# A change to a kernel

A Trainium2 kernel in raw Bass. Each change is traced through the code before it is run; then its result is given, and at the end why.

## The inputs

From the reference program:

~~~python
kernel_name = 'mk_gnn_ffn_d1_gnn_r16_f12fc8'
~~~

The reference program's inputs, by name, type and shape:

~~~text
x: float32 [6250, 256]
src: int32 [106250]
dst: int32 [106250]
edge_attr_4: float32 [106250, 4]
L0_gnn_mlp_w: float32 [5, 512, 256]
L0_gnn_mlp_b: float32 [5, 256]
L0_gnn_ew1: float32 [5, 1, 128]
L0_gnn_ew2: float32 [5, 3, 128]
L0_gnn_bn_g: float32 [5, 256]
L0_gnn_bn_b: float32 [5, 256]
L0_ffn_Wr: float32 [256, 8]
L0_ffn_W1s: float32 [256, 1024]
L0_ffn_b1s: float32 [1024]
L0_ffn_W2s: float32 [1024, 256]
L0_ffn_b2s: float32 [256]
L0_ffn_W1p: float32 [8, 256, 1024]
L0_ffn_b1p: float32 [8, 1024]
L0_ffn_W2p: float32 [8, 1024, 256]
L0_ffn_b2p: float32 [8, 256]
~~~

## The kernel

This version passes the check below. Parts that the changes do not touch are left out, as marked.

~~~python
from contextlib import ExitStack
import concourse.bass as bass
from concourse import mybir
F32 = mybir.dt.float32
BF16 = mybir.dt.bfloat16
I32 = mybir.dt.int32
ALU = mybir.AluOpType
ACT = mybir.ActivationFunctionType
AX_X = mybir.AxisListType.X
ds = bass.ds
P = 128
K = 4
R = 4
PARTS = 3
EPS = 1e-5
FAR = 1000000
# ... lines 17 to 22 stand in the diff
    E = src.shape[0]
    L = mlp_w.shape[0]
    X = wr.shape[1]
    F = w1s.shape[1]
    A = attr.shape[1]
    KD = D // P
    KF = F // P
    NT = -(-N // P)
    LAST = N - (NT - 1) * P
    NP = NT * P
    NC = -(-E // P)
    CB = -(-NC // P)
    COLS = CB * P
    FULLC = E // P
    REST = E - FULLC * P
    PAD_AT = -(-NC // K)
    MAXG = PAD_AT + R + 1
    HW = PARTS * D
    W0 = HW + 2
    AP3 = PARTS * A
    TB = 2
    TOK = TB * P
    EACH = -(-N // TOK)
    MAXB = 2 * N // TOK + X
    UN = 7
    US = NT // UN
    ND = 3 * UN
    NG = NT - ND
    FIRST_D = 1
    QT = 6
    NQ = -(-ND // QT)
    CELLS = P * NT * P
    ROOM = CELLS + P
    LOOK = LAGS * WIN
    WIN_MAX = min(E - (P - 1) * WIN - LOOK, E - P * EWIN) // P
    ROUNDS = (6, 10, WIN)
    assert NT == UN * US and US == 7 and WIN_MAX > 0
    assert KD == 2 and (PAD_AT + R) * K <= COLS and MAXG < 256 and REST > 0 and L >= 3
    assert (NT - 1) % 4 == 0 and NT * X <= 512
    rows0 = nc.dram_tensor("rows0", (NP, W0 // 2), I32).ap()
    rows = nc.dram_tensor("rows", (NP, HW), BF16).ap()
    attr_rows = nc.dram_tensor("attr_rows", (P, COLS * A), F32).ap()
    dense = nc.dram_tensor("dense", (ND * ROOM, 1), BF16).ap()
    expert_in = nc.dram_tensor("expert_in", ((MAXB + 1) * TOK, D), F32).ap()
    expert_out = nc.dram_tensor("expert_out", (MAXB * TOK, D), F32).ap()
    with ExitStack() as ctx:
        def sb(name, shape, dt=F32):
            return ctx.enter_context(nc.sbuf_tensor(name, shape, dt))
        def sem(name):
            return ctx.enter_context(nc.semaphore(name))
        bank = ctx.enter_context(nc.psum_tensor("bank", [P, 8, 512], F32))
        feat_t = sb("feat_t", [P, KD, NP])
        resid = sb("resid", [P, NT, D])
        ident = sb("ident", [P, P])
        iota_row = sb("iota_row", [P, P])
        iota_bf = sb("iota_bf", [P, P], BF16)
# ... lines 79 to 289 left out
                pe.wait_ge(placed, i - 3)
            of = {"dst": dst_f[:, b, :], "src": src_f[:, b, :], "attr": attr_in[:, b, :, a]}[what]
            pe.transpose(bank[:, i % 4, 0:P], of, ident[:]).then_inc(turned, 1)
        def place_edges(dve, i):
            what, b, a = TURNS[i]
            dve.wait_ge(turned, i + 1)
            col = slice(b * P, (b + 1) * P)
            to = {"dst": dst_col[:, col], "src": src_col[:, col], "attr": attr_col[:, col, a]}[what]
            dve.tensor_copy(to, bank[:, i % 4, 0:P]).then_inc(placed, 1)
        def loop(engine, n, body):
            body(0)
            with engine.Fori(1, n) as i:
                body(i)
        def wait_past(engine, what, value):
            if not isinstance(value, int) or value > 0:
                engine.wait_ge(what, value)
        def tile_stats(dve, a, b, done):
            assert a % 7 == b % 7 == 0
            with dve.Fori(a // 7, b // 7) as i:
                for u in range(7):
                    dve.bn_stats(tile(ln_stats, i * 7 + u), tile(resid, i * 7 + u)).then_inc(done, 1)
        def tile(ap, t):
            return ap[:, ds(t, 1), :].rearrange("p a s -> p (a s)")
        def nodes(t, n=1):
            return ds(t * P, n * P)
        def gated(engine):
            engine.sem_inc(gate, 1)
        class Norm:
            def __init__(self, name, banks, rows):
                self.banks = banks
                self.rows = rows
                self.slots = len(banks)
                self.ready = sem(name + "_ready")
                self.turned = sem(name + "_turned")
                self.placed = sem(name + "_placed")
            def normalise(self, act, t, s):
                act.wait_ge(self.turned, t + 1)
                gated(act)
                act.activation(self.rows[:, s, :], tile(resid, t), ACT.Identity, bias=ln_shift[:, ds(t, 1)],
                               scale=ln_rstd[:, ds(t, 1)]).then_inc(self.ready, 1)
            def turn(self, pe, t, s):
                pe.wait_ge(self.ready, t + 1)
                pe.wait_ge(self.placed, t + 1)
                for k in range(KD):
                    mm = pe.transpose(bank[:, self.banks[s], k * P:(k + 1) * P],
                                      self.rows[:, s, k * P:(k + 1) * P], ident[:])
                mm.then_inc(self.turned, 1)
            def place(self, dve, t, s):
                dve.wait_ge(self.turned, t + (self.slots + 1))
                dve.tensor_copy(feat_t[:, :, nodes(t)],
                                bank[:, self.banks[s], 0:D].rearrange("p (k n) -> p k n", k=KD))\
                    .then_inc(self.placed, 1)
        def tile_pairs(engine, body, rest=0):
            with engine.Fori(0, NT // 2) as i:
                for u in range(2):
# ... lines 345 to 352 stand in the diff
                        pool.wait_ge(dense_zero[i // QT], n)
                    else:
                        pool.wait_ge(scattered[i // QT], n * j)
                pool.indirect_dma_start(dense, bass.IndirectOffsetOnAxis(ap=scatter_at[:, i, j:j + 1], axis=0), times[:, i, j:j + 1], None,
                                        element_offset=i * ROOM).then_inc(scattered[i // QT], 16)
        def load_w1(sp, l):
            sp.dma_start(mix_w[:, 0:KD, :], mlp_w[ds(l, 1), 0:D, :].rearrange("a (k p) n -> p (a k) n", p=P)).then_inc(w1_in, 16)
        def load_w2(sp, l):
            with nc.allow_non_contiguous_dma(reason="the edge weights by features: 4 columns"):
                sp.dma_start(mix_w[:, KD:2 * KD, :], mlp_w[ds(l, 1), D:2 * D, :].rearrange("a (k p) n -> p (a k) n", p=P))\
                    .then_inc(w2_in, 16)
                sp.dma_start(edge_b[:, 0, A - 1:A], ew1[ds(l, 1), :, :].rearrange("a b p -> p (a b)")).then_inc(w2_in, 16)
                sp.dma_start(edge_b[:, 1, 0:A - 1], ew2[ds(l, 1), :, :].rearrange("a j p -> p (a j)")).then_inc(w2_in, 16)
        first_norm = Norm("norm", (5, 6), normed)
        COUNT_STEPS = -(-NC // (2 * CG))
        assert COUNT_STEPS >= NT
        with nc.Block() as block:
            @block.sync
            def _(sp):
                sp.wait_ge(padded, 2)
                for d, s in [*edge_parts(dst, dst_int, 1), *edge_parts(src, src_int, 1)]:
                    sp.dma_start(s, d).then_inc(edges_in, 16)
                sp.wait_ge(padded, 3)
                for d, s in edge_parts(attr, attr_in, A):
                    sp.dma_start(s, d).then_inc(attr_loaded, 16)
                sp.wait_ge(padded, 5)
                load_w2(sp, 0)
                load_w1(sp, 0)
                sp.wait_ge(zeros_ready, 2)
                sp.wait_ge(windows_in, 16 * 2 * ND)
                for i in range(ND):
                    sp.dma_start(dense[i * ROOM:i * ROOM + CELLS, :].rearrange("(p f) a -> p (f a)", p=P), zeros.bitcast(BF16))\
                        .then_inc(dense_zero[i // QT], 16)
                sp.wait_ge(edges_in, 16 * 6)
                sp.wait_ge(attr_loaded, 16 * 3)
                sp.wait_ge(w1_in, 16)
                sp.wait_ge(w2_in, 48)
                for part in range(2):
                    sp.wait_ge(x_in[part], 16 * len(list(x_runs(part))))
            @block.gpsimd
            def _(pool):
                pool.memset(ident[:], 0.0).then_inc(pre_p, 1)
                pool.wait_ge(pre_p, 1)
                pool.affine_select(out=ident[:], in_=ident[:], compare_op=ALU.not_equal, fill=1.0, base=0,
                                   pattern=[[-1, P]], channel_multiplier=1).then_inc(consts, 1)
                imp = dict(allow_small_or_imprecise_dtypes=True)
                pool.iota(iota_row[:], [[1, P]], 0, 0, **imp).then_inc(consts, 1)
                pool.iota(iota_bf[:], [[1, P]], 0, 0, **imp).then_inc(consts, 1)
                pool.iota(dense_of(neg_base[:]), [[-3 * P, UN], [-P, 3]], -FIRST_D * P, 0, **imp).then_inc(consts, 1)
                pool.iota(gathered_of(neg_base[:])[:, 1:UN, :], [[-4 * P, UN - 1], [-P, 4]], -(ND + 4) * P, 0, **imp)\
                    .then_inc(consts, 1)
                pool.iota(neg_base[:, 2:7:2], [[-P, 3]], -(ND + 1) * P, 0, **imp).then_inc(consts, 1)
                pool.memset(neg_base[:, 0:1], 0.0).then_inc(consts, 1)
                pool.iota(neg_d[:], [[-P, ND]], -FIRST_D * P, 0, **imp).then_inc(consts, 1)
                pool.iota(mask_at, [[40, 3], [12, 3]], 0, -1, **imp).then_inc(consts, 1)
# ... lines 408 to 417 left out
                for j in range(ROUNDS[0]):
                    scatter_round(pool, j)
            @block.vector
            def _(dve):
# ... lines 422 to 523 left out
                dve.sem_inc(first_norm.placed, 2)
# ... lines 525 to 581 left out
            def _(pe):
# ... lines 583 to 589 left out
                pe.sem_inc(counted, 2)
                pe.sem_inc(first_norm.turned, 2)
# ... lines 592 to 619 left out
        row0_lo = sem("row0_lo")
# ... lines 621 to 632 left out
        NPAIR = NT // 2 + 1
# ... lines 634 to 639 left out
        with nc.Block() as block:
            @block.sync
            def _(sp):
# ... lines 643 to 650 left out
                for u in range(UN):
                    sp.wait_ge(row0_lo, (u * US + US + 1) // 2)
# ... lines 653 to 663 left out
            def _(dve):
# ... lines 665 to 668 left out
                def rest(p):
                    if p >= 4:
                        dve.wait_ge(row0_lo, p - 3)
# ... lines 672 to 678 left out
                def low(p):
                    w = pair_width(p)
                    dve.wait_ge(row0_mid, p + 1)
                    dve.tensor_tensor(low_parts[:, p * 2:p * 2 + w, :], row0_room[:, p % 4, 0:w, :],
                                      high_parts[:, p * 2:p * 2 + w, D:2 * D], ALU.subtract).then_inc(row0_lo, 1)
                rest(0)
                rest(1)
                for p in range(NPAIR):
                    if p + 2 < NPAIR:
# ... lines 688 to 734 left out
                link(dve.tensor_tensor(g_two, g_two, g_use, ALU.mult))
                link(dve.tensor_tensor(g_start, g_start, g_two, ALU.add))
                link(dve.tensor_tensor(g_start, g_start, g_some, ALU.mult))
                link(dve.tensor_tensor(g_n, g_n, g_use, ALU.subtract))
                link(dve.tensor_scalar(g_n, g_n, 1.0, None, ALU.max))
                link(dve.tensor_tensor(by_three(d_at), later(g_first), by_three(d_from), ALU.subtract))
                link(dve.tensor_scalar(d_at, d_at, float(PAD_AT), None, ALU.add))
                link(dve.tensor_tensor(d_at, d_at, light[:], ALU.mult))
                link(dve.tensor_tensor(d_at, d_at, d_from, ALU.add))
                link(dve.tensor_tensor(d_n, d_last, d_from, ALU.subtract))
                link(dve.tensor_scalar(d_n, d_n, 1.0, None, ALU.add))
                link(dve.tensor_tensor(d_n, d_n, heavy, ALU.mult))
                link(dve.tensor_tensor(d_n, d_n, light[:], ALU.add))
                link(dve.tensor_tensor(by_three(base_m[:]), by_three(neg_d[:]), later(g_neg), ALU.subtract))
                link(dve.tensor_tensor(base_m[:], base_m[:], heavy, ALU.mult))
                link(dve.tensor_tensor(by_three(base_m[:]), by_three(base_m[:]), later(g_neg), ALU.add))
                dve.tensor_reduce(total[:, 0:1], g_n, AX_X, ALU.add)
                link(dve.tensor_reduce(total[:, 1:2], d_n, AX_X, ALU.add))
                link(dve.tensor_tensor(total[:, 0:1], total[:, 0:1], total[:, 1:2], ALU.add))
                link(dve.tensor_scalar(total[:, 1:2], total[:, 0:1], -1.0, -float(NG), ALU.mult, ALU.add))
                link(dve.tensor_copy(total_i[:, 0:1], total[:, 1:2]))
                link(dve.tensor_scalar(total_i[:, 1:2], total_i[:, 0:1], R - 1, None, ALU.bitwise_and))
                link(dve.tensor_copy(total[:, 2:3], total_i[:, 1:2]))
                link(dve.tensor_tensor(g_n[:, NG - 1:NG], g_n[:, NG - 1:NG], total[:, 2:3], ALU.add))
                link(dve.tensor_tensor(total[:, 3:4], total[:, 2:3], total[:, 1:2], ALU.subtract))
                dve.tensor_scalar(plan_h[:, NG + ND:NG + ND + 1], total[0:1, 3:4], 1.0 / R, None, ALU.mult)
                link(dve.memset(g_last[:, NG - 1:NG], float(PAD_AT)))
                link(dve.scalar_tensor_tensor(g_start, g_n, 256.0, g_start, ALU.mult, ALU.add))
                link(dve.tensor_scalar(g_start, g_start, float(PAD_AT), None, ALU.add))
                link(dve.scalar_tensor_tensor(g_start, g_last, 65536.0, g_start, ALU.mult, ALU.add))
                link(dve.scalar_tensor_tensor(d_at, d_n, 256.0, d_at, ALU.mult, ALU.add))
                link(dve.scalar_tensor_tensor(d_at, heavy, 65536.0, d_at, ALU.mult, ALU.add))
                dve.tensor_copy(plan_h[:, 0:NG], g_start[0:1, :])
                dve.tensor_copy(plan_h[:, NG:NG + ND], d_at[0:1, :])
            @block.scalar
            def _(act):
                def high(p):
                    act.wait_ge(row0_made, p + 1)
                    for u in range(pair_width(p)):
                        t = p * 2 + u
                        last = act.activation(high_parts[:, t, 0:D], bank[:, ROW0_BANKS[p % 4], u * D:(u + 1) * D], ACT.Copy,
                                              scale=dinv[:, t:t + 1])
                    last.then_inc(row0_hi, 1)
                def middle(p):
                    w = pair_width(p)
                    act.wait_ge(row0_rest, p + 1)
                    act.activation(high_parts[:, p * 2:p * 2 + w, D:2 * D], row0_room[:, p % 4, 0:w, :], ACT.Copy)\
                        .then_inc(row0_mid, 1)
                high(0)
                high(1)
                for p in range(NPAIR):
                    middle(p)
                    if p + 2 < NPAIR:
                        high(p + 2)
                act.wait_ge(edge_0_made, 1)
                for h in range(2):
# ... lines 791 to 798 stand in the diff
                for p in range(NPAIR):
                    if p >= 4:
                        pe.wait_ge(row0_rest, p - 3)
                    for u in range(pair_width(p)):
                        t = p * 2 + u
                        for k in range(KD):
                            mm = pe.matmul(bank[:, ROW0_BANKS[p % 4], u * D:(u + 1) * D], feat_t[:, k, t * P:(t + 1) * P],
                                           mix_w[:, KD + k, :], start=k == 0, stop=k == KD - 1)
                    mm.then_inc(row0_made, 1)
                for i in range(2 * CB, len(TURNS)):
                    turn_edges(pe, i)
                pe.wait_ge(placed, len(TURNS))
                for a in range(A):
                    k = 0 if a == A - 1 else 1
                    mm = pe.matmul(bank[:, a // 2, a % 2 * D:(a % 2 + 1) * D], edge_b[:, k, a:a + 1].to_broadcast([P, P]),
                                   mix_w[:, KD + k, :], start=True, stop=True)
                mm.then_inc(edge_0_made, 1)
        room = [0]
        def graph(n):
            room[0] += n
            assert room[0] <= 3 * SET + 1024
            return sets[:, room[0] - n:room[0]]
        GW = W0 + AP3 + 2
        assert NT * D // 2 == graph(NT * D // 2).shape[1]
        GOT0 = R * K * GW // 2
        GOT = R * K * HW // 2
        ring = graph(max(GOT, GOT0))
        got0 = ring[:, 0:GOT0].bitcast(BF16).rearrange("p (j d) -> p j d", d=GW)
        got0_words = ring[:, 0:GOT0].bitcast(I32).rearrange("p (j d) -> p j d", d=GW // 2)
        got = ring[:, 0:GOT].bitcast(BF16).rearrange("p (j d) -> p j d", d=HW)
        row_rest = ring[:, 0:4 * 2 * D].rearrange("p (s t d) -> p s t d", s=4, t=2)
        EDGE_ROWS = 10 * AP3
        NBLOCK = 3 * UN
        edge_rows = ring[:, 4 * 2 * D:4 * 2 * D + (NBLOCK - 1) * EDGE_ROWS + P]
        edge_left = ring[:, 4 * 2 * D + NBLOCK * P:4 * 2 * D + NBLOCK * P + 3 * NT * A]
        assert 4 * 2 * D + NBLOCK * P + 3 * NT * A <= GOT
        hot_room = row_out[:, :, :, :].rearrange("p a b d -> p (a b d)").bitcast(BF16)
        got_flat = ring[:, 0:GOT].bitcast(BF16)
        got0_flat = ring[:, 0:GOT0].bitcast(BF16)
        hot_flat, hot_2_flat = (hot_room[:, n * R * K * P:(n + 1) * R * K * P] for n in range(2))
        hot, hot_2 = (hot_room[:, n * R * K * P:(n + 1) * R * K * P].rearrange("p (j n) -> p j n", n=P) for n in range(2))
        DENSE_AT = 2 * COLS
        EDGE_T_AT = DENSE_AT + NT * P // 2
        dense_in_sb = arena[:, DENSE_AT:EDGE_T_AT].bitcast(BF16)
        edge_t = arena[:, EDGE_T_AT:EDGE_T_AT + NBLOCK * P // 2].bitcast(BF16)
        edge_low = arena[:, EDGE_T_AT + NBLOCK * P // 2:EDGE_T_AT + NBLOCK * P // 2 + D // 2].bitcast(BF16)
        assert EDGE_T_AT + NBLOCK * P // 2 + D // 2 <= arena.shape[1]
        normed_flat = normed[:, :, :].rearrange("p a d -> p (a d)")
        edge_r = normed_flat[:, 0:D]
        edge_high = normed_flat[:, D:D + D // 2].bitcast(BF16)
        edge_mid = normed_flat[:, D + D // 2:2 * D].bitcast(BF16)
        DENSE_PARTS = (0, 12, 24, 36, NT)
        MIX = (3, 6)
        ROW_BANKS = (4, 5, 6, 3)
        BATCHES = ((0, 4), (4, 3))
# ... lines 854 to 880 left out
        LG = 4
        NL = EWIN // LG
        HALF_W = EWIN // 2
        assert EWIN % LG == 0 and HALF_W * NT <= 512
        edge_dst = by_tile(work(EW).bitcast(I32))
        edge_src = by_tile(work(EW).bitcast(I32))
        edge_attr = work(EW * A).rearrange("p (i j a) -> p i j a", j=EWIN, a=A)
        edge_off = by_tile(work(EW))
        edge_lo = work(EW // 2).bitcast(BF16)
        edge_hi = by_tile(work(EW // 2).bitcast(BF16))
        edge_at = by_tile(work(EW // 2).bitcast(BF16))
        spread = work(2 * LG * P // 2).bitcast(BF16).rearrange("p (s n) -> p s n", s=2)
        picked_flat = work(EWIN * NT)
        picked_e = picked_flat.rearrange("p (j h) -> p j h", h=NT)
        edge_three = picked_flat[:, 0:ND * A].rearrange("p (i a) -> p i a", a=A)
        edge_hi_i = by_tile(work(EW).bitcast(I32))
        scale_e = work(EWIN)
        attr_e = work(2 * EWIN * A).rearrange("p (s j a) -> p s j a", s=2, a=A)
        attr_p = work(EWIN * AP3 // 2).bitcast(BF16).rearrange("p (j a) -> p j a", a=AP3)
        dinv_p = work((PARTS * NT + 1) // 2).bitcast(BF16)[:, 0:PARTS * NT].rearrange("p (n t) -> p n t", n=PARTS)
        dinv_r = work(NT)
        ident_b = work(P // 2).bitcast(BF16)
        lane = work(1)
        edge_hot = hot_room[:, 0:EWIN * P].rearrange("p (j n) -> p j n", n=P)
        hi_hot = hot_room[:, EWIN * P:EWIN * (P + NT)].rearrange("p (j h) -> p j h", h=NT)
        def look_bank(i, h):
            return bank[:, (2, 6)[i % 2] + h, 0:HALF_W * NT]
        edge_w_set = sem("edge_w_set")
        edge_made = sem("edge_made")
        edge_v_set = sem("edge_v_set")
        edge_rows_set = sem("edge_rows_set")
        edge_turned = sem("edge_turned")
        edge_t_set = sem("edge_t_set")
        index_ready = sem("index_ready")
        gathered = [sem(f"gathered{r}") for r in range(R)]
        landed = sem("landed")
        hot_in = sem("hot_in")
        lanes_in = sem("lanes_in")
        attr_v = sem("attr_v")
        dense_in = [sem(f"dense_in{part}") for part in range(4)]
        dense_used = sem("dense_used")
        edge_steps = sem("edge_steps")
        take_v = sem("take_v")
        x_back = [sem(f"x_back{i}") for i in range(2)]
        pad_zero = sem("pad_zero")
        group_done = sem("group_done")
        rows_hi = sem("rows_hi")
        rows_mid = sem("rows_mid")
        rows_lo = sem("rows_lo")
        sum_done = sem("sum_done")
        sum_taken = sem("sum_taken")
        sum_turned = sem("sum_turned")
        sum_placed = sem("sum_placed")
        mixed = sem("mixed")
        mix_kept = sem("mix_kept")
        relu_done = sem("relu_done")
        attr_in_ring = sem("attr_in_ring")
        edge_win = sem("edge_win")
        edge_set = sem("edge_set")
        spread_in = sem("spread_in")
        spread_taken = sem("spread_taken")
        spread_far = sem("spread_far")
        spread_used = sem("spread_used")
        picked_v = sem("picked_v")
        edge_parts_in = sem("edge_parts_in")
        edge_summed = sem("edge_summed")
        stats_v = sem("stats_v")
        var_ready = sem("var_ready")
        std_ready = sem("std_ready")
        stats2_v = sem("stats2_v")
        coeffs = sem("coeffs")
        coeffs2 = sem("coeffs2")
        applied = sem("applied")
        row_turned = sem("row_turned")
        row_taken = sem("row_taken")
        rows_stored = sem("rows_stored")
        ROW_STORES = sum(2 * len(runs) for _, runs in store_steps())
        def placed(engine, kind, a, b, slot):
            return nc.Fori(a, b, engines=bass.OrderedEngineSet([engine.engine]), head_slot={kind: slot})
        def in_layers(engine, body):
            body(0, True, False)
            with engine.Fori(1, L - 1) as l:
                body(l, False, False)
            body(L - 1, False, True)
        def counter(engine, name):
            r = engine.alloc_register(name)
            engine.reg_mov(r, 0)
            return r
        MAX_ALL = L * NT * MAXG
        FILL = 8 * P
        WORD = 1 << 24
        slots_zero = sem("slots_zero")
        with nc.Block() as block:
            @block.sync
            def _(sp):
                quad = counter(sp, "sp_quad")
                steps_h = sp.value_load(plan_h[:, NG + ND:NG + ND + 1], min_val=1, max_val=NT * MAXG)
                def layer(l, first, final):
                    if not final:
                        if not first:
                            sp.wait_ge(edge_made, l)
                            gated(sp)
                        load_w2(sp, l + 1)
                    with placed(sp, mybir.EngineType.SP, 0, steps_h, 0):
                        now = sp.snap(quad, min_val=0, max_val=MAX_ALL)
                        for r in range(R):
                            sp.wait_ge(gathered[r], now * (16 * K) + 16 * K)
                            if not first:
                                gated(sp)
                                sp.wait_ge(hot_in, now * R + (r + 1))
                                gated(sp)
                            sp.sem_inc(landed, 1)
                        sp.reg_add(quad, quad, 1)
                    if final:
                        sp.wait_ge(sum_done, l * NT + (NT - 1))
                        sp.wait_ge(pad_zero, 1)
                        for part in range(2):
                            for to, rows_of in x_runs(part):
                                sp.dma_start(to, rows_of).then_inc(x_back[part], 16)
                        return
                    sp.wait_ge(mixed, (l + 1) * NBATCH)
                    gated(sp)
                    load_w1(sp, l + 1)
                    for slots_done, runs in store_steps():
                        sp.wait_ge(rows_lo, l * NPAIR + (slots_done + 1) // 2 + 4)
                        gated(sp)
                        for slots, first_tile, n in runs:
                            to = rows[first_tile * P:(first_tile + n) * P, :].rearrange("(t p) d -> p t d", p=P)
                            sp.dma_start(to[:, :, 0:2 * D], high_parts[:, slots, :]).then_inc(rows_stored, 16)
                            sp.dma_start(to[:, :, 2 * D:HW], low_parts[:, slots, :]).then_inc(rows_stored, 16)
                sp.sem_inc(landed, R)
                for i in range(ND):
                    at = sp.value_load(starts_i[0:1, i:i + 1], min_val=0, max_val=WIN_MAX * P)
                    sp.dma_start(edge_attr[:, i, :, :].rearrange("p j a -> p (j a)"),
                                 attr[ds(at, P * EWIN), :].rearrange("(p j) a -> p (j a)", p=P)).then_inc(edge_win, 16)
                fill = [(expert_in, (MAXB + 1) * TOK), (expert_out, MAXB * TOK)]
                n = 0
                for rows_of, count in fill:
                    for a in range(0, count, FILL):
                        u = min(FILL, count - a) // P
                        sp.dma_start(rows_of[a:a + u * P, :].rearrange("(p u) d -> p u d", u=u),
                                     zero[:].bitcast(F32).unsqueeze(1).to_broadcast([P, u, D])).then_inc(slots_zero, 16)
                        n += 1
                        sp.wait_ge(slots_zero, 16 * n)
# ... lines 1025 to 1032 stand in the diff
                    if not first:
                        pool.wait_ge(rows_stored, l * (16 * ROW_STORES))
                        pool.wait_ge(edge_turned, -(-NBLOCK // 4))
                        gated(pool)
                    with placed(pool, mybir.EngineType.Pool, 0, steps_h, 0):
                        now = pool.snap(quad, min_val=0, max_val=MAX_ALL)
                        for r in range(R):
                            pool.wait_ge(index_ready, now * R + (r + 1))
                            gated(pool)
                            if not first:
                                pool.wait_ge(group_done, now * R + (r + 1))
                                gated(pool)
                            for j in range(r * K, r * K + K):
                                pool.indirect_dma_start(
                                    got0_words[:, j, 0:W0 // 2] if first else got[:, j, :], None, rows0 if first else rows,
                                    bass.IndirectOffsetOnAxis(ap=index[:, j:j + 1], axis=0)).then_inc(gathered[r], 16)
                        pool.reg_add(quad, quad, 1)
                    if final:
                        pool.wait_ge(sum_done, l * NT + (NT - 1))
                        pool.memset(resid[:, NT - 1, :], 0.0).then_inc(pad_zero, 1)
                        return
                    for p in range(NPAIR):
                        w = pair_width(p)
                        pool.wait_ge(row_taken, l * NPAIR + p + 5)
                        gated(pool)
                        pool.tensor_copy(high_parts[:, p * 2:p * 2 + w, D:2 * D], row_rest[:, p % 4, 0:w, :])\
                            .then_inc(rows_mid, 1)
                in_layers(pool, layer)
            @block.scalar
            def _(act):
                g = counter(act, "act_group")
                col = counter(act, "act_column")
                n_r = counter(act, "act_count")
                end = counter(act, "act_border")
                def indices(first):
                    now = act.snap(g, min_val=0, max_val=MAX_ALL)
                    c = act.snap(col, min_val=0, max_val=COLS - K)
                    act.wait_ge(group_done if first else landed, now + 1)
                    gated(act)
                    act.activation(index[:, ds(now % R * K, K)], src_col[:, ds(c, K)], ACT.Copy).then_inc(index_ready, 1)
                    if first:
                        act.wait_ge(attr_in_ring, now * 16 + 16)
                        gated(act)
                        act.dma_start(attr_got[:, ds(now % R * K, K), :].rearrange("p j a -> p (j a)"),
                                      attr_rows[:, ds(c * A, K * A)]).then_inc(attr_in_ring, 16)
                    act.reg_add(g, g, 1)
                    act.reg_add(col, col, K)
                def layer(l, first, final):
                    def relu(u, b):
                        off, n = BATCHES[b]
                        act.wait_ge(sum_placed, l * NT + u * US + (off + n + 1))
                        gated(act)
                        for k in range(KD):
                            span = feat_t[:, k, nodes(u * US + off, n)]
                            last = act.activation(span, span, ACT.Relu)
                        last.then_inc(relu_done, 1)
# ... lines 1089 to 1150 left out
                        inner(u * 4 + 3)
                        keep(u, 1)
                        load(u, 2, 3)
                        border()
                    def first_loads(l):
                        for part in range(2):
                            wait_past(act, dense_used, l * ND * 3 + (part - 2))
                            gated(act)
                            a, b = DENSE_PARTS[part:part + 2]
                            act.dma_start(dense_in_sb[:, a * P:b * P], dense_cells(0, a, b)).then_inc(dense_in[part], 16)
                    if first:
                        first_loads(0)
                    unit(0, True)
                    with placed(act, mybir.EngineType.Activation, 1, UN, 0) as u:
                        unit(u, False)
                    relu(UN - 1, 0)
                    relu(UN - 1, 1)
                    if not final:
                        first_loads(l + 1)
                    act.wait_ge(var_ready, l + 1)
                    act.activation(bn_std[:], bn_var[:], ACT.Sqrt).then_inc(std_ready, 1)
                    act.wait_ge(coeffs, l + 1)
                    def apply(i):
                        nt = min(BT, NT - i * BT)
                        for k in range(KD):
                            span = feat_t[:, k, i * BT * P:(i * BT + nt) * P]
                            last = act.activation(span, span, ACT.Identity if final else ACT.Relu,
                                                  bias=bn_shift[:, k:k + 1], scale=bn_scale[:, k:k + 1])
                        last.then_inc(applied, 1)
                    def high(p):
                        w = pair_width(p)
                        act.wait_ge(row_turned, l * NPAIR + p + 1)
                        gated(act)
                        for u in range(w):
                            t = p * 2 + u
                            last = act.activation(high_parts[:, t, 0:D], bank[:, ROW_BANKS[p % 4], u * D:(u + 1) * D], ACT.Copy,
                                                  scale=dinv[:, t:t + 1])
                        last.then_inc(rows_hi, 1)
                    if final:
                        for i in range(NB):
                            apply(i)
                        return
                    apply(0)
                    apply(1)
                    for p in range(NPAIR):
                        high(p)
                        if p % 2 == 0 and p // 2 + 2 < NB:
                            apply(p // 2 + 2)
                    if first:
                        for i in range(-(-NBLOCK // 4)):
                            a, b = i * 4 * P, min(NBLOCK, i * 4 + 4) * P
                            act.wait_ge(edge_turned, i + 1)
                            act.activation(edge_t[:, a:b], bank[:, EDGE_BANKS[i % 4], 0:b - a], ACT.Copy).then_inc(edge_t_set, 1)
                for i in range(ND):
                    at = act.value_load(starts_i[0:1, i:i + 1], min_val=0, max_val=WIN_MAX * P)
                    for flat, into in ((dst, edge_dst), (src, edge_src)):
                        act.dma_start(into[:, i, :], flat[ds(at, P * EWIN)].rearrange("(p j) -> p j", p=P))\
                            .then_inc(edge_win, 16)
                for n in range(ND * NL):
                    act.wait_ge(spread_in, n + 1)
                    if n >= 2:
                        act.wait_ge(spread_used, n - 1)
                    act.activation(spread[:, n % 2, :], bank[:, n % 2, :], ACT.Abs, bias=lane).then_inc(spread_far, 1)
                    act.wait_ge(spread_far, n + 1)
                    act.activation(spread[:, n % 2, :], spread[:, n % 2, :], ACT.Relu, bias=1.0, scale=-1.0)\
                        .then_inc(spread_taken, 1)
                for q in range(NQ):
                    act.wait_ge(scattered[q], 16 * min(QT, ND - q * QT) * WIN)
                act.wait_ge(edge_summed, ND + 1)
                act.sem_inc(sum_taken, 2)
                act.sem_inc(mix_kept, 1)
                act.dma_start(attr_got[:, 0:K, :].rearrange("p j a -> p (j a)"), attr_rows[:, 0:K * A])\
                    .then_inc(attr_in_ring, 16)
                in_layers(act, layer)
            @block.vector
            def _(dve):
                g = counter(dve, "dve_group")
                col = counter(dve, "dve_column")
                n_r = counter(dve, "dve_count")
                end = counter(dve, "dve_border")
                CHAIN = 4
                SPLIT = 7
                TAKE_STEPS = 5 * NG + 6 * ND
                ROWS_STEPS = 4
                def layer(l, first, final):
                    def place(u, c):
                        q = l * NT + u * US + c
                        b = 0 if c < 4 else 1
                        r = c - BATCHES[b][0]
                        dve.wait_ge(sum_turned, q + 2)
                        if r == 0:
                            dve.wait_ge(mix_kept, l * NBATCH + u * 2 + (b + 2))
                        gated(dve)
                        here = feat_t[:, :, nodes(u * US + c)]
                        dve.tensor_tensor(here, bank[:, 2, 0:D].rearrange("p (k n) -> p k n", k=KD), here, ALU.add)\
                            .then_inc(sum_placed, 1)
                    def stats(u, b, n):
                        m = u * 2 + b
                        dve.wait_ge(relu_done, l * NBATCH + m + 1)
                        for k in range(KD):
                            last = dve.bn_stats(bn_rec[:, k, ds(m, 1), :].rearrange("p a s -> p (a s)"),
                                                feat_t[:, k, ds((u * US + BATCHES[b][0]) * P, n)])
                        return last
                    def ones(base, base_2=None):
                        now = dve.snap(g, min_val=0, max_val=MAX_ALL)
                        c = dve.snap(col, min_val=0, max_val=COLS - K)
                        at = now % R * K
                        dve.wait_ge(group_done, now + 1)
                        gated(dve)
                        dst_here = dst_col[:, ds(c, K)].unsqueeze(2).to_broadcast([P, K, P])
                        lanes = bank[:, 7, 0:P].unsqueeze(1).to_broadcast([P, K, P])
                        ins = dve.scalar_tensor_tensor(hot[:, ds(at, K), :], lanes, base, dst_here, ALU.subtract, ALU.is_equal)
                        if base_2 is not None:
                            ins = dve.scalar_tensor_tensor(hot_2[:, ds(at, K), :], lanes, base_2, dst_here,
                                                           ALU.subtract, ALU.is_equal)
                        if first:
# ... lines 1267 to 1332 left out
                    def edge_weights():
# ... lines 1334 to 1355 left out
                        dve.sem_inc(edge_v_set, 1)
# ... lines 1357 to 1425 left out
                    def turned_pair(p, w):
                        dve.wait_ge(row_turned, l * NPAIR + p + 1)
                        gated(dve)
                        return bank[:, ROW_BANKS[p % 4], 0:w * D].rearrange("p (t d) -> p t d", t=w)
                    def rest(p):
                        w = pair_width(p)
                        dve.wait_ge(rows_lo, l * NPAIR + p + 1)
                        gated(dve)
                        dve.wait_ge(rows_hi, l * NPAIR + p + 1)
# ... lines 1435 to 1441 left out
                    def low(p):
                        w = pair_width(p)
                        dve.wait_ge(rows_mid, l * NPAIR + p + 1)
# ... lines 1445 to 1454 left out
                    def final_stats(p):
                        dve.wait_ge(row_taken, l * NPAIR + p + 5)
                        for t in range(p * 2, min(p * 2 + 2, NT)):
                            dve.bn_stats(ln_stats[:, t, :], resid[:, t, :]).then_inc(stats2_v, 1)
                    if final:
                        add_final(0)
                        for p in range(NPAIR):
                            if p + 1 < NPAIR:
# ... lines 1463 to 1467 left out
                    for p in range(NPAIR):
                        if p + 2 < NPAIR:
# ... lines 1470 to 1506 left out
                dve.wait_ge(edge_win, 16 * 3 * ND)
# ... lines 1508 to 1511 left out
                dve.sem_inc(edge_set, 1)
# ... lines 1513 to 1516 left out
                def pick(i):
                    chain(dve.tensor_tensor(hi_hot, over(iota_bf[:, 0:NT], 1, [P, EWIN, NT]),
                                            over(edge_hi[:, i, :], 2, [P, EWIN, NT]), ALU.is_equal))
                    dve.wait_ge(spread_used, (i + 1) * NL)
# ... lines 1521 to 1545 left out
                dve.sem_inc(row_taken, 4)
                dve.sem_inc(rows_lo, 4)
                dve.sem_inc(sum_placed, 1)
                in_layers(dve, layer)
            @block.tensor
            def _(pe):
# ... lines 1552 to 1563 left out
                def layer(l, first, final):
# ... lines 1565 to 1706 left out
                    pe.wait_ge(row_taken, l * NPAIR + 4)
# ... lines 1708 to 1726 left out
                    for i in range(NB):
                        pe.wait_ge(applied, l * NB + i + 1)
                        for t in range(i * BT, min(i * BT + BT, NT), 2):
                            pe.wait_ge(row_taken, l * NPAIR + t // 2 + 1)
# ... lines 1731 to 1756 left out
                def look_up(n):
                    i = n // NL
                    if n % NL == 0:
# ... lines 1760 to 1764 left out
                    for u in range(LG):
                        j = n % NL * LG + u
# ... lines 1767 to 1770 left out
                    mm.then_inc(spread_used, 1)
# ... lines 1772 to 1779 left out
                for n in range(ND * NL):
# ... lines 1781 to 1783 left out
                    if n % NL == NL - 1 and n > NL:
                        sum_edges(n // NL - 1)
                look_up(ND * NL - 1)
                sum_edges(ND - 1)
                pe.wait_ge(edge_parts_in, ND + 1)
                pe.sem_inc(group_done, R)
                pe.sem_inc(sum_turned, 1)
# ... lines 1791 to 1816 left out
        with nc.Block() as block:
# ... lines 1818 to 1829 left out
            def _(dve):
# ... lines 1831 to 1841 left out
                dve.sem_inc(second_norm.placed, second_norm.slots)
# ... lines 1843 to 1866 left out
            def _(pe):
# ... lines 1868 to 1871 left out
                pe.sem_inc(second_norm.turned, second_norm.slots)
# ... lines 1873 to 1916 left out
        before = room(P // 2).bitcast(BF16)
# ... lines 1918 to 1979 left out
        with nc.Block() as block:
# ... lines 1981 to 1990 left out
            def _(act):
                act.wait_ge(shifted, 1)
                act.activation(prob, prob2, ACT.Exp).then_inc(powers, 1)
                act.sem_inc(shared.hidden_ready, 4)
# ... lines 1995 to 1999 left out
            def _(pe):
                pe.sem_inc(shared.down_done, KF)
# ... lines 2002 to 2008 left out
            def _(dve):
# ... lines 2010 to 2014 left out
                dve.sem_inc(shared.sums_taken, 1)
# ... lines 2016 to 2144 left out
        def experts(engine, name, body, before=None, after=None):
# ... lines 2146 to 2159 left out
        with nc.Block() as block:
            @block.sync
            def _(sp):
# ... lines 2163 to 2166 left out
                def body(e, s, at):
# ... lines 2168 to 2172 left out
                    sp.sem_inc(out_free, 1)
                sp.sem_inc(out_free, 1)
# ... lines 2175 to 2179 left out
            def _(pool):
                for s in range(2):
                    pool.sem_inc(set_ready[s], 1)
                with pool.Fori(0, X // 2 - 1) as v:
                    for s in range(2):
# ... lines 2185 to 2190 left out
                        pool.sem_inc(set_ready[s], 1)
            @block.scalar
            def _(act):
                def body(e, s, at):
                    routed.scalar(act, at, lambda c: bias1[:, ds(e * KF + c, 1)], TB)
                act.sem_inc(routed.hidden_ready, 4)
                experts(act, "act_blocks", body)
            @block.vector
            def _(dve):
# ... lines 2200 to 2210 left out
                dve.sem_inc(rows_placed, 1)
                dve.sem_inc(routed.sums_taken, 1)
# ... lines 2213 to 2215 left out
            def _(pe):
# ... lines 2217 to 2231 left out
                pe.sem_inc(routed.down_done, KF)
                pe.sem_inc(rows_turned, 1)
# ... lines 2234 to 2320 left out
~~~

## The check

Each version is built for the chip and then run in the instruction-level simulator with its race detector on. The run must end, and the outputs must be finite and agree with the reference within bounds. A version can fail by a data race, a semaphore race, a deadlock, NaN or inf, wrong values, a read of memory that it has not written, or a refusal by the build. The simulator fills memory that was never written with NaN and refuses most reads of bytes that still belong to an earlier tile.

## Change 1, to the kernel above

~~~diff
--- before.py
+++ after.py
@@ -17,6 +17,7 @@
 WIN = 19
 EWIN = 20
 LAGS = 4
+HOLD = 4
 def build(nc, x, src, dst, attr, mlp_w, mlp_b, ew1, ew2, bn_g, bn_b,
           wr, w1s, b1s, w2s, b2s, w1p, b1p, w2p, b2p, out):
     N, D = x.shape
@@ -345,8 +346,10 @@
                     body(i * 2 + u, u)
             for t in range(NT - 1, NT + rest):
                 body(t, t % 2)
-        def scatter_round(pool, j):
+        def scatter_round(pool, j, held=None):
             for i in range(ND):
+                if held is not None:
+                    held(j * ND + i)
                 if i % QT == 0:
                     n = 16 * min(QT, ND - i)
                     if j == 0:
@@ -791,8 +794,12 @@
                     act.activation(edge_0[:, h * 2:h * 2 + 2, :], bank[:, h, :].rearrange("p (a d) -> p a d", d=D), ACT.Copy)
             @block.gpsimd
             def _(pool):
+                def held(k):
+                    k -= ROUNDS[0] * ND
+                    if k % HOLD == 0 and k >= 4 * HOLD:
+                        pool.wait_ge(row0_lo, min(NPAIR, (k - 3 * HOLD) * 2 // 5))
                 for j in range(ROUNDS[0], ROUNDS[1]):
-                    scatter_round(pool, j)
+                    scatter_round(pool, j, held)
             @block.tensor
             def _(pe):
                 pe.wait_ge(w2_in, 48)
@@ -1025,8 +1032,14 @@
                 in_layers(sp, layer)
             @block.gpsimd
             def _(pool):
+                def held(k):
+                    k -= ROUNDS[1] * ND
+                    if k % HOLD == 0 and 3 * HOLD <= k < 11 * HOLD:
+                        pool.wait_ge(edge_win, 16 * min(3 * ND, 2 * (k - 10)))
+                    if k % HOLD == 0 and k >= 13 * HOLD:
+                        pool.wait_ge(spread_used, min(ND * NL, (k - 12 * HOLD) * 7 // 10))
                 for j in range(ROUNDS[1], ROUNDS[2]):
-                    scatter_round(pool, j)
+                    scatter_round(pool, j, held)
                 quad = counter(pool, "pool_quad")
                 steps_h = pool.value_load(plan_h[:, NG + ND:NG + ND + 1], min_val=1, max_val=NT * MAXG)
                 def layer(l, first, final):
~~~

### Trace

1. Hunk by hunk.
 - Hunk 1 adds the constant `HOLD = 4`.
 - Hunk 2 gives `scatter_round` an optional `held`, called with `j * ND + i` before each scatter. The scatter's own waits, `dense`, `scatter_at`, `times` and `scattered` are unaltered.
 - Hunk 3, second block, Pool: waits on `row0_lo` during rounds 6 to 9.
 - Hunk 4, third block, Pool: waits on `edge_win` and then `spread_used` during rounds 10 to 18.
 - No buffer, bank, shape or operand changes.

2. Constants. `NT == UN * US` with both 7 gives NT = 49. ND = 21, QT = 6, NQ = 4, NPAIR = 49 // 2 + 1 = 25. EWIN = 20 and LG = 4 give NL = 5, so ND * NL = 105. ROUNDS = (6, 10, 19).

3. Hunk 2, first block. `scatter_round(pool, j)` for j = 0..5 leaves `held` as None, so nothing is added there. In the later blocks the call comes ahead of the `i % QT == 0` test. That test still runs afterwards, so `pool.wait_ge(scattered[i // QT], n * j)` is still issued before each group. For group 0, n = 96 and j = 6 gives 576. That is every increment of the six earlier rounds of this group, with no later one issued yet. The ordering of scatters into `dense` is untouched.

4. Hunk 3, values. k starts at 6*21 - 126 = 0 and ends at 9*21 + 20 - 126 = 83. Waits occur for k = 16, 20, ..., 80. At k = 16 the value is 4*2//5 = 1. At k = 48 it is 36*2//5 = 14. At k = 80 it is min(25, 68*2//5 = 27) = 25. The sequence is nondecreasing.

5. Can `row0_lo` reach 25? `low(p)` ends in `.then_inc(row0_lo, 1)` once per pair, for 25 pairs. It needs `row0_mid`, from ScalarE's `middle(p)`, which needs `row0_rest` from `rest(p)`. ScalarE's `high(p)` needs `row0_made`. TensorE's matmuls wait on `w2_in` and `row0_rest`. None of the printed links is a Pool instruction of this block. `rest(p)` for p >= 4 waits `row0_lo >= p - 3`, and `low(p-4)` has supplied that. The Sync lines wait on `row0_lo` as well and add nothing to it. Lines 672 to 678 and the loop's tail at 688 are left out. On what is printed, no cycle passes through Pool.

6. Is the `row0_lo` wait well defined at a middle value? All increments come from VectorE instructions, whose queue the Trainium skill calls strict FIFO. Value 14 therefore means pairs 0 to 13 and nothing else. This wait has one possible set of increments behind it.

7. Hunk 4, `spread_used`. k = 0..188 after subtracting 210. Waits occur at k = 52, 56, ..., 188. k = 52 gives 4*7//10 = 2. k = 120 gives 72*7//10 = 50. k = 188 gives 140*7//10 = 98, below 105, so the cap is not reached. The increments come from `mm.then_inc(spread_used, 1)` in `look_up`, one TensorE matmul per n. The skill says MATMULs complete in program order, so each middle value is well defined.

8. Could the `spread_used` wait close a cycle? ScalarE runs its whole n loop over `spread_in`, `spread_used` and `spread_far` first. Only after it comes `act.wait_ge(scattered[q], 16 * min(QT, ND - q * QT) * WIN)`. The wait for all scatters is thus behind the spread steps that Pool needs. VectorE's `pick(i)` waits on `(i + 1) * NL` of `spread_used`. The printed TensorE loop calls `look_up` and `sum_edges`. Several inner lines are omitted, but no printed wait in the chain asks for a scatter of rounds 10 to 18. No hang follows from these lines.

9. Hunk 4, `edge_win`. Waits occur for k = 12, 16, ..., 40. k = 12 gives 16 * 4 = 64. k = 24 gives 16 * 28 = 448. k = 40 gives 16 * 60 = 960. The total available is 16 * 63 = 1008, so each value is reachable. The incrementers are DMAs issued by Sync (21, into `edge_attr`) and by ScalarE (42, into `edge_dst` and `edge_src`). Neither stream waits on Pool in the printed lines, so no hang arises here.

10. Which increments satisfy `edge_win >= 64`? Sync issues its 21 DMAs back to back, each with `.then_inc(edge_win, 16)`. ScalarE issues 42 back to back onto the same semaphore. No wait stands between any two of them. The value 64 can be four Sync DMAs, four ScalarE DMAs, a mixture, or partial counts of many. The skill's DMA page says completion is not FIFO per issuing engine, and that two DMAs in flight sharing a semaphore can fill each other's count. Every value from 64 to 960 is a partial total reached by an unfixed set.

11. Does some line order the increments with the wait? The other printed consumer is `dve.wait_ge(edge_win, 16 * 3 * ND)`, value 1008. It needs all 63 DMAs, so their order cannot matter. The printed DMA waits elsewhere also avoid an ambiguous middle. `edges_in` waits for 16 * 6, `w2_in` for 48, `dense_zero` for a whole group, and `slots_zero` waits after each issue with `16 * n`. `scattered` is waited on at whole past rounds. For `edge_win` no such line exists: Pool's wait stands in its own queue, unordered against later DMAs on two other queues.

12. Does it help that Pool reads nothing from the edge windows? The wait is only for pacing, so no data hazard or wrong value follows. The scatters touch `dense`, and the windows go to `edge_dst`, `edge_src` and `edge_attr`. The semaphore check concerns the wait itself: different increments can meet `edge_win >= 64`, whether or not data hangs on it.

13. Remaining places. `row0_lo` and `edge_win` are both made before the blocks that use them, and `spread_used` likewise. The new names in `held` are local closures, and `k` is a Python integer, so the conditions resolve at build time. No operand legality or space question arises. Delaying scatters removes no wait, and the full-count waits on `scattered` by ScalarE still cover rounds to 19.

14. Weighing. The `row0_lo` and `spread_used` waits rest on in-order increments of one engine and close. The `edge_win` waits rest on partial counts of 63 concurrent DMAs from two queues. That is ambiguous on every schedule, starting with the wait at k = 12 in round 10. Values and data ordering would otherwise be intact, so the expected first failure is a semaphore race on `edge_win`. The remaining doubt is whether the detector objects to a wait that protects no data.

Verdict before the run: it fails with a semaphore race (chance of passing: 17 in 100).

### Result

The version failed with a semaphore race.

~~~text
SemaphoreRace: Pool (I-3574) waits for semaphore $187 edge_win >= 64, which can be met by Activation (I-4674) (incremented it to 16), Activation (I-4675) (incremented it to 32), SP (I-2904) (incremented it to 48), Activation (I-4687) (incremented it to 64) and also by Activation (I-4688) (incremented it to 96), SP (I-2932) (incremented it to 112), Activation (I-4700) (incremented it to 128), Activation (I-4701) (incremented it to 144): on hardware the wait may pass after either.
~~~

## Trying a fix

Step 10 already found this fault. `edge_win >= 64` needs 64 of the 1008 increments from 63 unordered DMAs; the message shows one set with SP (I-2904) and another with SP (I-2932). The repair has to count all 63, as the printed VectorE wait does.

~~~diff
--- before.py
+++ after.py
@@ -1035,6 +1035,6 @@
                 def held(k):
                     k -= ROUNDS[1] * ND
-                    if k % HOLD == 0 and 3 * HOLD <= k < 11 * HOLD:
-                        pool.wait_ge(edge_win, 16 * min(3 * ND, 2 * (k - 10)))
+                    if k == 3 * HOLD:
+                        pool.wait_ge(edge_win, 16 * 3 * ND)
                     if k % HOLD == 0 and k >= 13 * HOLD:
                         pool.wait_ge(spread_used, min(ND * NL, (k - 12 * HOLD) * 7 // 10))
~~~

At k = 12 Pool now waits once for 16 * 3 * 21 = 1008, a total that only the complete set of 63 DMAs can reach. The printed SP and ScalarE lines issue them without waiting for Pool, so no cycle is visible. Scatters from k = 12 stay held behind the windows, in one step instead of eight. The remaining risk is a fault on `spread_used`, whose later waits this failure hid and whose chain runs partly through left-out lines. Chance of passing: 87 in 100.

The patched version passed the check.

The run confirms that waiting for all 63 window DMAs removes the race and that the kept waits on `row0_lo` and `spread_used` hang nothing in the simulator; the patched version was not run on a chip. The patch cures the fault. It gives up the gradual pacing: from k = 12 the scatters stand behind all the windows, where the change let them follow in eight steps. The try's sentence that the repair has to count all 63 is too strict: full-count waits on separate semaphores for groups of the windows would also leave no uncounted increment on the semaphore waited on, and could keep some of the steps, if the VectorE wait were changed to match. That form was not run. The printed code shows no further place to mend.

## Why change 1 failed

The deciding rule comes from the message: different increments must not be able to meet one wait. An increment left uncounted is safe when it is ordered after the wait or after the counted increments, and here the other DMAs are ordered after neither. The Trainium skill's DMA page supports this: completion is not FIFO per issuing engine. Before the change, the printed wait on `edge_win` asked for the full total.

On a chip the printed code suggests no harm: Pool's scatters read `scatter_at` and `times` and write `dense`, so passing early alters only pacing. No chip run shows this.

The trace in hindsight. Steps 10 and 11 decided it, and both hold. The recount agrees: 64, 448 and 960 at k = 12, 24 and 40, out of 1008; 1, 14 and 25 for `row0_lo`; 2, 50 and 98 for `spread_used`. Steps 5 and 8 rested partly on left-out lines. The patched version keeps both of those waits and passed, which settles for the simulator that they neither hang nor race. Step 14's open doubt, whether the detector objects to a wait that protects no data, is settled by the message: it does.

To carry over. When a wait is added on a semaphore that several DMAs or engines increment, check that each increment it does not count is ordered after the wait or after the increments it counts. A full total leaves none uncounted; for DMAs like these, a partial count is safe only with that order. The checker rejects a wait that different increments can meet even when the waiting engine reads none of the data.
